# A change to a kernel

A Trainium2 kernel in Tile for eight cores. Each change is traced through the code before it is run; then its result is given, and at the end why.

## The reference

~~~python
import numpy as np
import jax
import jax.numpy as jnp
def _softmax(x, axis=-1):
    return jax.nn.softmax(x, axis=axis)
def _gelu(x):
    return jax.nn.gelu(x, approximate=True)
def _silu(x):
    return jax.nn.silu(x)
def _sigmoid(x):
    return jax.nn.sigmoid(x)
def _layernorm(x, axis=-1, eps=1e-05):
    m = jnp.mean(x, axis=axis, keepdims=True)
    v = jnp.var(x, axis=axis, keepdims=True)
    return (x - m) / jnp.sqrt(v + eps)
def _scatter_add(tgt, idx, src, axis=0):
    return tgt.at[idx].add(src)
def _segment_sum(src, seg, n):
    return jax.ops.segment_sum(src, seg, n)
kernel_name = 'mk_seq_postln_d1_jaxref_r8_d03870'
def setup_float32(seed: int=0):
    np.random.seed(seed)
    _w = jnp.asarray
    def _L0_attn_setup():
        import jax, jax.numpy as jnp
        import numpy as np
        import math
        D_MODEL = 128
        NUM_HEADS = 16
        HEAD = D_MODEL // NUM_HEADS
        EPS = 1e-05
        def _layernorm(x, w, b):
            mean = jnp.mean(x, axis=-1, keepdims=True)
            var = jnp.var(x, axis=-1, keepdims=True)
            return (x - mean) * w / jnp.sqrt(var + EPS) + b
        key = jax.random.key(0)
        ks = jax.random.split(key, 5)
        x = jax.random.normal(ks[0], (2, 256, D_MODEL), dtype=jnp.float32)
        wq = jax.random.uniform(ks[1], (NUM_HEADS, D_MODEL, HEAD), dtype=jnp.float32) * 0.02
        wk = jax.random.uniform(ks[2], (NUM_HEADS, D_MODEL, HEAD), dtype=jnp.float32) * 0.02
        wv = jax.random.uniform(ks[3], (NUM_HEADS, D_MODEL, HEAD), dtype=jnp.float32) * 0.02
        wo = jax.random.uniform(ks[4], (D_MODEL, D_MODEL), dtype=jnp.float32) * 0.02
        ln_w = jnp.ones((D_MODEL,), dtype=jnp.float32)
        ln_b = jnp.zeros((D_MODEL,), dtype=jnp.float32)
        return {'x': x, 'ln_w': ln_w, 'ln_b': ln_b, 'wq': wq, 'wk': wk, 'wv': wv, 'wo': wo}
    _L0_attn_in = _L0_attn_setup()
    def _L0_ffn_setup():
        import jax, jax.numpy as jnp
        import numpy as np
        ALPHA = 1.0
        key = jax.random.key(0)
        ks = jax.random.split(key, 7)
        B, S, IN, OUT = (8, 1024, 128, 128)
        RANK, DDIM, UDIM = (4, 100, 50)
        return {'hidden_states': jax.random.normal(ks[0], (B, S, IN), dtype=jnp.float32), 'W': jax.random.normal(ks[1], (OUT, IN), dtype=jnp.float32) * 0.02, 'b': jax.random.normal(ks[2], (OUT,), dtype=jnp.float32) * 0.02, 'lora_down': jax.random.normal(ks[3], (RANK, DDIM), dtype=jnp.float32) * 0.1, 'lora_up': jax.random.normal(ks[4], (UDIM, RANK), dtype=jnp.float32) * 0.1, 'down_aux': jax.random.normal(ks[5], (DDIM, IN), dtype=jnp.float32) * 0.03, 'up_aux': jax.random.normal(ks[6], (OUT, UDIM), dtype=jnp.float32) * 0.03}
    _L0_ffn_in = _L0_ffn_setup()
    _d = {'L0_attn_x': _L0_attn_in['x'], 'L0_attn_ln_w': _L0_attn_in['ln_w'], 'L0_attn_ln_b': _L0_attn_in['ln_b'], 'L0_attn_wq': _L0_attn_in['wq'], 'L0_attn_wk': _L0_attn_in['wk'], 'L0_attn_wv': _L0_attn_in['wv'], 'L0_attn_wo': _L0_attn_in['wo'], 'L0_ffn_W': _L0_ffn_in['W'], 'L0_ffn_b': _L0_ffn_in['b'], 'L0_ffn_lora_down': _L0_ffn_in['lora_down'], 'L0_ffn_lora_up': _L0_ffn_in['lora_up'], 'L0_ffn_down_aux': _L0_ffn_in['down_aux'], 'L0_ffn_up_aux': _L0_ffn_in['up_aux']}
    _x0 = _d['L0_attn_x']
    _d['L0_attn_x'] = jax.random.normal(jax.random.fold_in(jax.random.key(0), 1), (32, 256, 128), dtype=_x0.dtype)
    del _x0
    return _d
def reference_float32(L0_attn_x, L0_attn_ln_w, L0_attn_ln_b, L0_attn_wq, L0_attn_wk, L0_attn_wv, L0_attn_wo, L0_ffn_W, L0_ffn_b, L0_ffn_lora_down, L0_ffn_lora_up, L0_ffn_down_aux, L0_ffn_up_aux):
    def _L0_attn_ref(x, ln_w, ln_b, wq, wk, wv, wo):
        import jax, jax.numpy as jnp
        import numpy as np
        import math
        D_MODEL = 128
        NUM_HEADS = 16
        HEAD = D_MODEL // NUM_HEADS
        EPS = 1e-05
        def _layernorm(x, w, b):
            mean = jnp.mean(x, axis=-1, keepdims=True)
            var = jnp.var(x, axis=-1, keepdims=True)
            return (x - mean) * w / jnp.sqrt(var + EPS) + b
        y = _layernorm(x, ln_w, ln_b)
        seq_len = y.shape[-2]
        q = jnp.einsum('bsd,hde->bhse', y, wq)
        k = jnp.einsum('bsd,hde->bhse', y, wk)
        v = jnp.einsum('bsd,hde->bhse', y, wv)
        scores = jnp.einsum('bhse,bhte->bhst', q, k) / math.sqrt(HEAD)
        causal = jnp.triu(jnp.full((seq_len, seq_len), -jnp.inf, dtype=scores.dtype), k=1)
        scores = scores + causal
        weights = jax.nn.softmax(scores, axis=-1)
        attn = jnp.einsum('bhst,bhte->bshe', weights, v)
        attn = attn.reshape(*attn.shape[:-2], -1)
        out = attn @ wo
        return out + x
    def _L0_ffn_ref(hidden_states, W, b, lora_down, lora_up, down_aux, up_aux):
        import jax, jax.numpy as jnp
        import numpy as np
        ALPHA = 1.0
        lilora_weight = up_aux @ (lora_up @ (lora_down @ down_aux))
        base = jnp.einsum('bsi,oi->bso', hidden_states, W) + b
        delta = jnp.einsum('bsi,oi->bso', hidden_states, lilora_weight)
        return base + ALPHA * delta
    x = L0_attn_x
    x = _layernorm(x + _L0_attn_ref(x, L0_attn_ln_w, L0_attn_ln_b, L0_attn_wq, L0_attn_wk, L0_attn_wv, L0_attn_wo), axis=-1)
    x = _layernorm(x + _L0_ffn_ref(x, L0_ffn_W, L0_ffn_b, L0_ffn_lora_down, L0_ffn_lora_up, L0_ffn_down_aux, L0_ffn_up_aux), axis=-1)
    return x
_drawn_inputs = setup_float32
def setup_float32(seed=0):
    import zlib
    import numpy as np
    out = dict(_drawn_inputs(seed))
    spreads = {'L0_attn_ln_w': (1.0, 0.6), 'L0_attn_ln_b': (0.0, 0.8)}
    factors = {'L0_attn_wq': 8.0,
     'L0_attn_wk': 8.0,
     'L0_attn_wv': 8.0,
     'L0_attn_wo': 8.0,
     'L0_ffn_b': 8.553,
     'L0_ffn_lora_down': 3.965,
     'L0_ffn_lora_up': 4.372,
     'L0_ffn_down_aux': 3.672,
     'L0_ffn_up_aux': 4.074}
    for name, (base, spread) in spreads.items():
        noise = np.random.default_rng([zlib.crc32(name.encode()), seed]).standard_normal(out[name].shape)
        drawn = base * np.exp(spread * noise) if base else spread * noise
        out[name] = jnp.asarray(drawn.astype(out[name].dtype))
    for name, factor in factors.items():
        out[name] = (out[name] * factor).astype(out[name].dtype)
    return out
def setup_inputs():
    return {k: jnp.asarray(v).astype(jnp.bfloat16) for k, v in setup_float32(0).items()}
def reference(**inputs):
    out = reference_float32(**{k: v.astype(jnp.float32) for k, v in inputs.items()})
    return jax.tree.map(lambda v: v.astype(jnp.bfloat16), out)
~~~

## The kernel

This version passes the check below.

~~~python
import concourse.bass as bass
import concourse.tile as tile
from concourse import mybir
from concourse.libnrt import PhysicalAddress, logical_to_physical_core_id
from concourse.replica_groups import get_dma_mask_from_physical
F32 = mybir.dt.float32
BF16 = mybir.dt.bfloat16
AF = mybir.ActivationFunctionType
ALU = mybir.AluOpType
ENG = mybir.EngineType
P = 128
NB = 4
S = 256
D = 128
H = 16
E = 8
EPS = 1e-5
PAIRS = (False, True, True, False)
GROUPS = [list(range(8))]
REC_MIN, REC_MAX = 1e-33, 1e20
def input_shard_spec():
    return {}
def _route(arm):
    rank = arm.logical % 8
    root = logical_to_physical_core_id(arm.logical - rank, arm.node_id_4)
    pa = PhysicalAddress.from_phys(root, node_id=arm.node_id_4)
    mask = None if rank == 0 else get_dma_mask_from_physical(int(arm) % 128, root)
    return rank, pa, mask
ORDER = """
ident kz1 va2 ident2 cmat warm0 va0 hmj kz0 va1 warm1 va3 hm warm3 kz2 warm4 warm8 kz3 x0 a00st warm2 a01st r00ln
warm6 r00ex lnw lnwf wq wqs qzz2 xh00 r01ln warm7 r01ex xh01 warm5 wk wks lnb lnbf tpx01 qzz3 x1 a1st tpx00 warm9
warm10 xT00 r1ln xT01 wv r1ex mq00 mk00 warm11 nm1 q00 x2 k0v0_0 warm12 xh1 k0v2_0 z0 mq01 mv00 k0v1_0 x3 mk01 mv01
k0v3_0 warm13 q01 k0v2_1 wo z1 sc000 k0v3_1 k0v1_1 vaug00 a2st k0v0_1 warm14 pt000 tpx1 sc001 xT1 a3st mq1 pt001 mk1
pm000 sc010 k1 ffw vaug01@DVE r2ln kv1_1 q1 sc011 r2ex bbc pt010 nm2 nm3 pm001 kv0_1 xh2@DVE mv1 ff0 av000 vaug1
kv2_1 pt011 tpx2 sc012 ff1 pm010 kv3_1 z1h1 ff2 av001 xT2 pt012 xh3 sc013 ff3 z1h0 mq2 av010 pm011 pt013 q2 sc100
woc pm012 z1_2 mk2 ff4 pt100 sc101 z2_2 pm013 ff5 av012 z3_2 k2 pt101 av011 pm100 sc110 kv0_2 tpx3 av013 kv1_2 pt110
xT3 sc111 pm101 onw0 z0_2 mq3 mk3 pt111 mv2 sc112 kv2_2 q3 pm110 k3 tpw0 kv3_2 av100 pt112 oTw0 sc113 pm111 vaug2
kv2_3 zw0 pt113 av101 kv1_3 pm112 bw0st sc200 kv0_3 av111 zbw0 pt200 av110 pm113 z0_3 sc210 z2_3 av112 rbw0ln pt210
av113 pm200 sc201 z1_3 onw1 tp2w0 z3_3 rbw0ex pt201 sc211 zTw0 pm210 kv3_3 tpw1 mv3 uw0 pt211 oTw1 sc212 pm201 yw0
zw1 cw0st pt212 av200 sc213 pm211 vaug3 av210 rcw0ln bw1st pt213 av201 pm212 sc300 zbw1 av211 rcw0ex rbw1ln av212
pm213 pt300 yow0 tp2w1 sc310 zTw1 sndw0 av213 rbw1ex pt310 uw1 pm300 sc301 onw2 yw1 pt301 tpw2 pm310 sc311 oTw2
cw1st zw2 storew0 pt311 pm301 sc312 zbw2 av300 bw2st pt312 tp2w2 sc313 pm311 zTw2 av301 rbw2ln uw2 rcw1ln pm312 onw3
rbw2ex pt313 yw2 tpw3 av312 av310 oTw3 rcw1ex cw2st pm313 zw3 yow1@ACT av311 zbw3 rcw2ln av313 bw3st sndw1 rcw2ex
tp2w3 zTw3@ACT onw4 rbw3ln uw3 rbw3ex yow2@ACT tpw4 yw3 oTw4 cw3st zw4 sndw2 zbw4 rcw3ln bw4st rcw3ex tp2w4 storew1
zTw4@ACT yow3 rbw4ln flag1 uw4 rbw4ex sndw3 flag0 yw4 sndf cw4st storew2 rcw4ln rcw4ex yow4 sndw4 storew3 storew4
"""
class Plan:
    def __init__(self, pools):
        self.ops, self.writer, self.pools = [], {}, pools
    def op(self, name, eng, dur, fn, reads=(), writes=(), b=0, use=(), alloc=None, at=0, extra=0, bank=None, alt=None):
        o = dict(name=name, i=len(self.ops), eng=eng, dur=dur, fn=fn, b=b, at=at, extra=extra, alloc=alloc,
                 use=list(use) + ([alloc[1]] if alloc else []), reads=list(reads), writes=list(writes) + [name])
        o["bank"] = o["use"] if bank is None else [bank]
        o["alt"] = alt
        self.ops.append(o)
    def emit(self):
        by = {o["name"]: o for o in self.ops}
        for n in ORDER.split():
            n, _, other = n.partition("@")
            (by[n]["alt"][2] if other else by[n]["fn"])()
def exact(tc, nc, x_d, out, cp, scp, opp, msp, c):
    V, A, G, PE_ = nc.vector, nc.scalar, nc.gpsimd, nc.tensor
    AX = mybir.AxisListType.X
    def ct(shape, name, dt=BF16):
        return cp.tile(shape, dt, name="e_" + name)
    def ms(shape=(P, 512), dt=F32):
        return msp.tile(list(shape), dt, name="ms")
    def stats(src, mv, rs, st):
        for t in range(2):
            V.bn_stats(out=st[:, t, :], in_=src[:, t, :])
        for t in range(2):
            V.bn_aggr(out=mv[:, t, :], in_=st[:, t, :])
        V.tensor_scalar(out=rs[:], in0=mv[:, :, 1], scalar1=EPS, scalar2=None, op0=ALU.add)
        A.activation(out=rs[:], in_=rs[:], func=AF.Ln)
        A.activation(out=rs[:], in_=rs[:], func=AF.Exp, scale=-0.5)
    cm = ct([P, 2, S], "cm", F32)
    G.memset(cm[:], 0.0)
    G.affine_select(out=cm[:], in_=cm[:], pattern=[[P, 2], [-1, S]], compare_op=ALU.is_ge, fill=-3.0e38, base=0,
                    channel_multiplier=1)
    x, xh, xT = ct([P, 2, D], "x"), ct([P, 2, D], "xh"), ct([P, S], "xT")
    q, k = ct([P, S], "q"), ct([P, S], "k")
    mv, rs, st = ct([P, 2, 2], "mv", F32), ct([P, 2], "rs", F32), ct([P, 2, 6], "st", F32)
    mv1, rs1 = ct([P, 2, 2], "mv1", F32), ct([P, 2], "rs1", F32)
    sm, pr, pT = ct([P, 4, S], "sm", F32), ct([P, 4, S], "pr"), ct([P, 8, P], "pT")
    mx, rec = ct([P, 4, 1], "mx", F32), ct([P, 4, 1], "rec", F32)
    on, oT = ct([P, 2, H, E], "on"), ct([P, S], "oT")
    zb, zT, y, yo = ct([P, 2, D], "zb"), ct([P, 2, P], "zT"), ct([P, 2, D], "y", F32), ct([P, 2, D], "yo")
    kv, z, vaug = c["kv"], c["z"], c["vaug"]
    NBATCH = x_d.shape[0]
    with tc.For_i(0, NBATCH, 1) as b:
        nc.sync.dma_start(out=x[:], in_=x_d[bass.ds(b, 1)].rearrange("o (t p) d -> p (o t) d", p=P))
        stats(x, mv, rs, st)
        for t in range(2):
            V.tensor_scalar(out=xh[:, t, :], in0=x[:, t, :], scalar1=mv[:, t, 0:1], scalar2=rs[:, t:t + 1],
                            op0=ALU.subtract, op1=ALU.mult)
        tp = ms([P, 2, P], BF16)
        for t in range(2):
            PE_.transpose(tp[:, t, :], xh[:, t, :], c["ident"][:])
        V.tensor_scalar(out=xT[:], in0=tp[:].rearrange("p t s -> p (t s)"), scalar1=c["lnf"][:, 0:1],
                        scalar2=c["lnf"][:, 1:2], op0=ALU.mult, op1=ALU.add)
        qk = ms()
        PE_.matmul(qk[:, 0:S], lhsT=c["wqs"][:], rhs=xT[:], start=True, stop=True)
        PE_.matmul(qk[:, S:2 * S], lhsT=c["wks"][:], rhs=xT[:], start=True, stop=True)
        V.tensor_copy(out=q[:], in_=qk[:, 0:S])
        V.tensor_copy(out=k[:], in_=qk[:, S:2 * S])
        for j in range(4):
            r = slice(32 * j, 32 * j + 32)
            V.tensor_copy(out=kv[r, j, :], in_=k[r, :])
        for t in range(2):
            hs = slice(t * P, t * P + P)
            V.tensor_tensor(out=z[:, :, hs], in0=q[:, hs].unsqueeze(1).broadcast_to((P, 4, P)), in1=c["hm"][:],
                            op=ALU.mult)
        vp = ms()
        for t in range(2):
            PE_.matmul(vp[:, t * P:(t + 1) * P], lhsT=xT[:, t * P:(t + 1) * P], rhs=c["wvs"], start=True, stop=True)
        V.tensor_copy(out=vaug[:, :, :, 0:E], in_=vp[:, 0:S].rearrange("p (t h e) -> p t h e", t=2, h=H))
        for t in range(2):
            with tc.For_i(0, 4, 1) as j:
                sc = scp.tile([P, 2, 512], F32, name="sc")
                s4 = sc[:].rearrange("p a (b t) -> p (a b) t", b=2)
                for g in range(4):
                    PE_.matmul(s4[:, g, :], lhsT=z[:, g, t * P:(t + 1) * P],
                               rhs=kv[:, bass.ds(j, 1), :].rearrange("p o t -> p (o t)"), start=True, stop=True)
                V.tensor_tensor(out=sm[:], in0=s4, in1=cm[:, t:t + 1, :].broadcast_to((P, 4, S)), op=ALU.add)
                V.tensor_reduce(out=mx[:], in_=sm[:], axis=AX, op=ALU.max)
                V.tensor_tensor(out=sm[:], in0=sm[:], in1=mx[:].broadcast_to((P, 4, S)), op=ALU.subtract)
                A.activation(out=pr[:], in_=sm[:], func=AF.Exp)
                pp = ms([P, 8, P], BF16)
                for g in range(4):
                    for u in range(2):
                        PE_.transpose(pp[:, 2 * g + u, :], pr[:, g, u * P:(u + 1) * P], c["ident"][:])
                V.tensor_copy(out=pT[:], in_=pp[:])
                o = opp.tile([P, 4, E + 1], F32, name="o")
                for g in range(4):
                    for u in range(2):
                        PE_.matmul(o[:, g, :], lhsT=pT[:, 2 * g + u, :],
                                   rhs=vaug[:, u, bass.ds(4 * j + g, 1), :].rearrange("p o e -> p (o e)"),
                                   start=u == 0, stop=u == 1)
                V.reciprocal(out=rec[:], in_=o[:, :, E:E + 1])
                V.tensor_tensor(out=on[:, t, bass.ds(4 * j, 4), :], in0=o[:, :, 0:E],
                                in1=rec[:].broadcast_to((P, 4, E)), op=ALU.mult)
        tp = ms([P, 2, P], BF16)
        for t in range(2):
            PE_.transpose(tp[:, t, :], on[:, t, :, :].rearrange("p h e -> p (h e)"), c["ident"][:])
        V.tensor_copy(out=oT[:], in_=tp[:].rearrange("p t s -> p (t s)"))
        zp = ms([P, 2, D])
        for t in range(2):
            PE_.matmul(zp[:, t, :], lhsT=c["ident2"][:], rhs=x[:, t, :], start=True, stop=False)
            PE_.matmul(zp[:, t, :], lhsT=oT[:, t * P:(t + 1) * P], rhs=c["woc"][:], start=False, stop=True)
        V.scalar_tensor_tensor(out=zb[:], in0=mv[:, :, 0:1].broadcast_to((P, 2, D)), scalar=-2.0, in1=zp[:],
                               op0=ALU.mult, op1=ALU.add)
        stats(zp, mv1, rs1, st)
        tp = ms([P, 2, P], BF16)
        for t in range(2):
            PE_.transpose(tp[:, t, :], zb[:, t, :], c["ident"][:])
        V.tensor_copy(out=zT[:], in_=tp[:])
        up = ms([P, 2, D])
        for t in range(2):
            PE_.matmul(up[:, t, :], lhsT=zT[:, t, :], rhs=c["weT"][:], start=True, stop=True)
        for t in range(2):
            V.scalar_tensor_tensor(out=y[:, t, :], in0=up[:, t, :], scalar=rs1[:, t:t + 1], in1=c["bc"][:],
                                   op0=ALU.mult, op1=ALU.add)
        stats(y, mv1, rs1, st)
        V.tensor_tensor(out=yo[:], in0=y[:], in1=rs1[:].unsqueeze(2).broadcast_to((P, 2, D)), op=ALU.mult)
        nc.sync.dma_start(out=out[bass.ds(b, 1)].rearrange("o (t p) d -> p (o t) d", p=P), in_=yo[:])
def kernel(tc, ins, outs):
    nc = tc.nc
    out = outs[0]
    x_d = ins["L0_attn_x"]
    V, A, G, PE_ = nc.vector, nc.scalar, nc.gpsimd, nc.tensor
    with (
        tc.tile_pool(name="const", bufs=1) as cp,
        tc.psum_pool(name="sc", bufs=2) as scp,
        tc.psum_pool(name="op", bufs=1) as opp,
        tc.psum_pool(name="ms", bufs=3) as msp,
    ):
        def ct(shape, name, dt=BF16):
            return cp.tile(shape, dt, name=name)
        xs = ct([P, NB, 2, D], "xs")
        def load_x(*bs):
            for arm in tc.SwitchCoreId([ENG.SP], n=256):
                r0 = (arm.logical % 8) * NB
                for b in bs:
                    nc.sync.dma_start(out=xs[:, b], in_=x_d[r0 + b].rearrange(
                        "(p t) d -> p t d" if PAIRS[b] else "(t p) d -> p t d", t=2))
        def load_w(eng, n, t):
            eng.dma_start(out=t[:], in_=ins["L0_attn_" + n].rearrange("h d e -> d h e"))
        w3 = {n: ct([P, H, E], n) for n in ("wq", "wk", "wv")}
        lnw, lnb = ct([P, 1], "lnw"), ct([P, 1], "lnb")
        wo, W, ua = ct([P, D], "wo"), ct([P, D], "W"), ct([P, 50], "ua")
        da, ldT, luT = ct([100, D], "da"), ct([100, 4], "ldT"), ct([4, 50], "luT")
        bcol = ct([P, 1], "bcol")
        col = lambda a: a.rearrange("(p o) -> p o", o=1)
        with tc.manual_schedule(engines={ENG.SP, ENG.Activation}):
            load_x(0)
            A.preload_act_table_set("natural_log_exp_and_others")
            load_w(A, "wq", w3["wq"])
            nc.sync.dma_start(out=lnw[:], in_=col(ins["L0_attn_ln_w"]))
            load_w(nc.sync, "wk", w3["wk"])
            nc.sync.dma_start(out=lnb[:], in_=col(ins["L0_attn_ln_b"]))
            load_x(1)
            load_w(nc.sync, "wv", w3["wv"])
            load_x(2, 3)
            nc.sync.dma_start(out=wo[:], in_=ins["L0_attn_wo"][:, :])
            nc.sync.dma_start(out=da[:], in_=ins["L0_ffn_down_aux"][:, :])
            nc.sync.dma_start(out=ldT[:], in_=ins["L0_ffn_lora_down"].rearrange("r k -> k r"))
            nc.sync.dma_start(out=luT[:], in_=ins["L0_ffn_lora_up"].rearrange("u r -> r u"))
            nc.sync.dma_start(out=ua[:], in_=ins["L0_ffn_up_aux"][:, :])
            nc.sync.dma_start(out=W[:], in_=ins["L0_ffn_W"][:, :])
            nc.sync.dma_start(out=bcol[:], in_=col(ins["L0_ffn_b"]))
        pl = Plan({"sc": 2, "o": 1, "ms": 3})
        op = pl.op
        T = {}
        def ms(key, shape=(P, 512), dt=F32):
            T[key] = msp.tile(list(shape), dt, name="ms")
            return T[key]
        for n, t in (("x0", 2520), ("wq", 3420), ("lnw", 3400), ("wk", 4400), ("lnb", 4450), ("x1", 4600), ("wv", 5600),
                     ("x2", 6000), ("x3", 6400), ("wo", 6700), ("ffw", 9000)):
            op(n, "X" + n, 0, lambda: None, at=t)
        ones, ident, ident2 = ct([P, P], "ones"), ct([P, P], "ident"), ct([P, P], "ident2")
        hm = ct([P, 4, P], "hm")
        hmi = ct([P, 4, 32], "hmi", F32)
        hmj = ct([P, 4], "hmj", F32)
        qz = [ct([P, 4, S], f"qz{b}") for b in range(NB)]
        kvt = [ct([P, 4, S], f"kv{b}") for b in range(NB)]
        vaug = [ct([P, 2, H, E + 1], f"vaug{b}") for b in range(NB)]
        def c_ident():
            G.memset(ones[:], 1.0)
            G.affine_select(out=ident[:], in_=ones[:], pattern=[[1, P]], compare_op=ALU.is_equal,
                            fill=0.0, base=0, channel_multiplier=-1)
        op("ident", "POOL", 400, c_ident)
        op("hmj", "DVE", 200, lambda: V.tensor_reduce(out=hmj[:], in_=ident[:].rearrange("p (a g) -> p g a", g=4),
                                                      axis=mybir.AxisListType.X, op=ALU.add), reads=["ident"])
        op("hm", "DVE", 330, lambda: V.tensor_copy(out=hm[:], in_=hmj[:].unsqueeze(2).broadcast_to((P, 4, P))),
           reads=["hmj"])
        op("ident2", "DVE", 100, lambda: V.tensor_scalar(out=ident2[:], in0=ident[:], scalar1=2.0, scalar2=None,
                                                         op0=ALU.mult), reads=["ident"], b=1)
        for b in range(NB):
            e, eng, d = (V, "DVE", 541) if b < 2 else (G, "POOL", 881)
            op(f"kz{b}", eng, d, lambda b=b, e=e: e.memset(kvt[b][:], 0.0), b=b)
            if b > 1:
                op(f"qzz{b}", "POOL", 881, lambda b=b: G.memset(qz[b][:], 0.0), b=b)
            op(f"va{b}", "POOL", 300, lambda b=b: G.memset(vaug[b][:], 1.0), b=b)
        def warm(i):
            if i == 0:
                T["warm"] = opp.tile([P, 512], F32, name="o")
            PE_.matmul(T["warm"][:], lhsT=kvt[1][:, 0, 0:P], rhs=kvt[1][:, 0:2, :], start=True, stop=True)
        for i in range(15):
            op(f"warm{i}", "PE", 427 if i < 9 else 220, lambda i=i: warm(i), alloc=("o", "warm") if i == 0 else None,
               reads=["kz1"] if i == 0 else ["warm0"], use=["warm"], at=0 if i < 9 else 4700 + 450 * (i - 9))
        def rstd(nm, rs, reads, writes, b):
            op(nm + "ln", "ACT", 95, lambda: A.activation(out=rs, in_=rs, func=AF.Ln), reads=reads, b=b)
            op(nm + "ex", "ACT", 95, lambda: A.activation(out=rs, in_=rs, func=AF.Exp, scale=-0.5), reads=[nm + "ln"],
               writes=writes, b=b)
        def stats(nm, n, src, mv, rs, reads, use, b):
            st = ct([P, n, 6], f"st{nm}", F32)
            def f():
                for t in range(n):
                    V.bn_stats(out=st[:, t, :], in_=src(t))
                for t in range(n):
                    V.bn_aggr(out=mv[:, t, :], in_=st[:, t, :])
                V.tensor_scalar(out=rs, in0=mv[:, :, 1], scalar1=EPS, scalar2=None, op0=ALU.add)
            op(nm + "st", "DVE", 273 * n + 175, f, reads=reads, use=use, b=b)
        mv0 = ct([P, NB, 2, 2], "mv0", F32)
        rs0 = ct([P, NB, 2], "rs0", F32)
        for t in range(2):
            stats(f"a0{t}", 1, lambda _, t=t: xs[:, 0, t, :], mv0[:, 0, t:t + 1], rs0[:, 0, t:t + 1], ["x0"], (), 0)
            rstd(f"r0{t}", rs0[:, 0, t:t + 1], [f"a0{t}st"], [f"rs00{t}"], 0)
        for b in range(1, NB):
            stats(f"a{b}", 2, lambda t, b=b: xs[:, b, t, :], mv0[:, b], rs0[:, b], [f"x{b}"], (), b)
        for lo, hi in ((1, 2), (2, 4)):
            rstd(f"r{lo}", rs0[:, lo:hi], [f"a{b}st" for b in range(lo, hi)], [f"rs0{b}" for b in range(lo, hi)], lo)
        perm = lambda w: w.rearrange("d (j g) e -> d j e g", g=4)
        view = lambda t: t[:].rearrange("d (j e g) -> d j e g", j=4, g=4)
        wqs, wks, wvs = ct([P, P], "wqs"), ct([P, P], "wks"), w3["wv"][:].rearrange("p h e -> p (h e)")
        sc8 = 1.0 / (8.0 ** 0.5)
        lnf = ct([P, 2], "lnf", F32)
        op("lnwf", "POOL", 100, lambda: G.tensor_copy(out=lnf[:, 0:1], in_=lnw[:]), reads=["lnw"])
        op("lnbf", "POOL", 100, lambda: G.tensor_copy(out=lnf[:, 1:2], in_=lnb[:]), reads=["lnb"])
        op("wqs", "ACT", 200, lambda: A.mul(out=view(wqs), in_=perm(w3["wq"][:]), mul=sc8), reads=["wq"],
           alt=("DVE", 196, lambda: V.tensor_scalar(out=view(wqs), in0=perm(w3["wq"][:]), scalar1=sc8, scalar2=None,
                                                    op0=ALU.mult)))
        op("wks", "ACT", 200, lambda: A.copy(out=view(wks), in_=perm(w3["wk"][:])), reads=["wk"],
           alt=("DVE", 196, lambda: V.tensor_copy(out=view(wks), in_=perm(w3["wk"][:]))))
        cst, cmv = ct([P, 6], "cst", F32), ct([P, 2], "cmv", F32)
        woc, weT, bc = ct([P, D], "woc"), ct([P, D], "weT"), ct([P, D], "bc", F32)
        cmat, bbc = ct([P, P], "cmat"), ct([P, P], "bbc")
        op("cmat", "DVE", 100, lambda: V.tensor_scalar(out=cmat[:], in0=ident[:], scalar1=-1.0 / D, scalar2=None,
                                                       op0=ALU.add), reads=["ident"], b=1)
        op("bbc", "POOL", 250, lambda: G.tensor_copy(out=bbc[:], in_=bcol[:].broadcast_to((P, P))), reads=["ffw"], b=1)
        def f_woc():
            V.bn_stats(out=cst[:], in_=wo[:])
            V.bn_aggr(out=cmv[:], in_=cst[:])
            V.tensor_scalar(out=woc[:], in0=wo[:], scalar1=cmv[:, 0:1], scalar2=None, op0=ALU.subtract)
        op("woc", "DVE", 540, f_woc, reads=["wo"], b=1)
        a_sb, b_sb, uaT = ct([4, D], "a_sb"), ct([50, D], "b_sb"), ct([50, D], "uaT")
        def ff(i, e=None):
            cp = A.copy if e == "ACT" else V.tensor_copy
            if i == 0:
                ps = ms("ff")
                PE_.matmul(ps[0:4, 0:128], lhsT=ldT[:], rhs=da[:], start=True, stop=True)
                PE_.matmul(ps[0:50, 256:384], lhsT=ua[:], rhs=cmat[:], start=True, stop=True)
                return
            ps = T["ff"]
            if i == 1:
                cp(out=a_sb[:], in_=ps[0:4, 0:128])
                cp(out=uaT[:], in_=ps[0:50, 256:384])
            if i == 2:
                PE_.matmul(ps[0:50, 128:256], lhsT=luT[:], rhs=a_sb[:], start=True, stop=True)
            if i == 3:
                cp(out=b_sb[:], in_=ps[0:50, 128:256])
            if i == 4:
                PE_.matmul(ps[:, 384:512], lhsT=b_sb[:], rhs=uaT[:], start=True, stop=False)
                PE_.matmul(ps[:, 384:512], lhsT=W[:], rhs=cmat[:], start=False, stop=False)
                PE_.matmul(ps[:, 384:512], lhsT=ident[:], rhs=cmat[:], start=False, stop=True)
                PE_.matmul(ps[:, 0:128], lhsT=bbc[:], rhs=cmat[:], start=True, stop=True)
            if i == 5:
                cp(out=weT[:], in_=ps[:, 384:512])
                cp(out=bc[:], in_=ps[:, 0:128])
        for i, (e, d) in enumerate((("PE", 210), ("DVE", 400), ("PE", 110), ("DVE", 200), ("PE", 300), ("DVE", 400))):
            op(f"ff{i}", e, d, lambda i=i: ff(i), b=1,
               reads=["ffw", "ident", "cmat"] if i == 0 else [f"ff{i - 1}"] + ["bbc"] * (i == 4),
               alloc=("ms", "ff") if i == 0 else None, use=["ff"],
               alt=("ACT", d * 0.8, lambda i=i: ff(i, "ACT")) if e == "DVE" else None)
        def front0():
            xh, xT, q = ct([P, 2, D], "xh0"), ct([P, S], "xT0"), ct([P, S], "q0")
            kv, z = kvt[0], qz[0]
            for t in range(2):
                K = lambda n, t=t: f"{n}0{t}"
                ts = slice(t * P, t * P + P)
                op(K("xh"), "DVE", 223, lambda t=t: V.tensor_scalar(
                    out=xh[:, t, :], in0=xs[:, 0, t, :], scalar1=mv0[:, 0, t, 0:1], scalar2=rs0[:, 0, t:t + 1],
                    op0=ALU.subtract, op1=ALU.mult), reads=[K("rs0")])
                op(K("tpx"), "PE", 66, lambda t=t, K=K: PE_.transpose(ms(K("tpx"), [P, P], BF16)[:], xh[:, t, :], ident[:]),
                   reads=[K("xh"), "ident"], alloc=("ms", K("tpx")))
                op(K("xT"), "DVE", 255, lambda ts=ts, K=K: V.tensor_scalar(
                    out=xT[:, ts], in0=T[K("tpx")][:], scalar1=lnf[:, 0:1], scalar2=lnf[:, 1:2], op0=ALU.mult, op1=ALU.add),
                   reads=[K("tpx"), "lnwf", "lnbf"], use=[K("tpx")])
                def mq(ts=ts, K=K):
                    T[K("qk")] = scp.tile([P, 2, 512], F32, name="sc")
                    PE_.matmul(T[K("qk")][:, 0, 0:P], lhsT=wqs[:], rhs=xT[:, ts], start=True, stop=True)
                op(K("mq"), "PE", 66, mq, reads=[K("xT"), "wqs"], alloc=("sc", K("qk")), bank=K("bkq"))
                op(K("mk"), "PE", 66, lambda ts=ts, K=K: PE_.matmul(T[K("qk")][:, 1, 0:P], lhsT=wks[:], rhs=xT[:, ts],
                                                                  start=True, stop=True),
                   reads=[K("xT"), "wks", K("mq")], use=[K("qk")], bank=K("bkk"))
                op(K("mv"), "PE", 66, lambda ts=ts, K=K: PE_.matmul(ms(K("vp"))[:, 0:P], lhsT=xT[:, ts], rhs=wvs,
                                                                  start=True, stop=True),
                   reads=[K("xT"), "wv"], alloc=("ms", K("vp")))
                op(K("vaug"), "ACT", 158, lambda t=t, K=K: A.copy(
                    out=vaug[0][:, t, :, 0:E], in_=T[K("vp")][:, 0:P].rearrange("p (h e) -> p h e", h=H)),
                   reads=[K("mv"), "va0"], use=[K("vp")],
                   alt=("DVE", 198, lambda t=t, K=K: V.tensor_copy(
                       out=vaug[0][:, t, :, 0:E], in_=T[K("vp")][:, 0:P].rearrange("p (h e) -> p h e", h=H))))
                for j in range(4):
                    r = slice(32 * j, 32 * j + 32)
                    op(f"k0v{j}_{t}", "ACT", 158, lambda j=j, r=r, ts=ts, K=K: A.copy(out=kv[r, j, ts],
                                                                                  in_=T[K("qk")][r, 1, 0:P]),
                       reads=[K("mk"), "kz0"], use=[K("qk")], bank=K("bkk"))
                op(K("q"), "DVE", 198, lambda ts=ts, K=K: V.tensor_copy(out=q[:, ts], in_=T[K("qk")][:, 0, 0:P]),
                   reads=[K("mq")], use=[K("qk")], bank=K("bkq"))
                op(f"z{t}", "DVE", 335, lambda ts=ts: V.tensor_tensor(
                    out=z[:, :, ts], in0=q[:, ts].unsqueeze(1).broadcast_to((P, 4, P)), in1=hm[:], op=ALU.mult),
                   reads=[K("q"), "hm"])
        def front(b):
            xh, xT = ct([P, 2, D], f"xh{b}"), ct([P, S], f"xT{b}")
            q, k, kv, z = ct([P, S], f"q{b}"), ct([P, S], f"k{b}"), kvt[b], qz[b]
            nm = ct([P, 2], f"nm{b}", F32)
            K = lambda n: f"{n}{b}"
            xTv = xT[:].rearrange("f (p t) -> f t p", t=2) if PAIRS[b] else xT[:].rearrange("f (t p) -> f t p", t=2)
            def xhat():
                for t in range(2):
                    G.tensor_scalar(out=xh[:, t, :], in0=xs[:, b, t, :], scalar1=rs0[:, b, t:t + 1],
                                    scalar2=nm[:, t:t + 1], op0=ALU.mult, op1=ALU.add)
            op(K("nm"), "DVE", 75, lambda: V.scalar_tensor_tensor(
                out=nm[:], in0=mv0[:, b, :, 0], scalar=-1.0, in1=rs0[:, b], op0=ALU.mult, op1=ALU.mult),
               reads=[K("rs0")], b=b)
            def xhat_v():
                for t in range(2):
                    V.tensor_scalar(out=xh[:, t, :], in0=xs[:, b, t, :], scalar1=rs0[:, b, t:t + 1],
                                    scalar2=nm[:, t:t + 1], op0=ALU.mult, op1=ALU.add)
            op(K("xh"), "POOL", 842, xhat, reads=[K("nm")], b=b, alt=("DVE", 446, xhat_v))
            def tr():
                tp = ms(K("tpx"), [P, 2, P], BF16)
                for t in range(2):
                    PE_.transpose(tp[:, t, :], xh[:, t, :], ident[:])
            op(K("tpx"), "PE", 131, tr, reads=[K("xh"), "ident"], alloc=("ms", K("tpx")), b=b)
            op(K("xT"), "DVE", 330, lambda: V.tensor_scalar(
                out=xTv, in0=T[K("tpx")][:], scalar1=lnf[:, 0:1], scalar2=lnf[:, 1:2], op0=ALU.mult, op1=ALU.add),
               reads=[K("tpx"), "lnwf", "lnbf"], use=[K("tpx")], b=b)
            def proj(lo, w):
                def f():
                    qk = ms(K("qk")) if lo == 0 else T[K("qk")]
                    PE_.matmul(qk[:, lo:lo + S], lhsT=w[:], rhs=xT[:], start=True, stop=True)
                return f
            def mvv():
                vp = ms(K("vp"))
                for t in range(2):
                    PE_.matmul(vp[:, t * P:(t + 1) * P], lhsT=xT[:, t * P:(t + 1) * P], rhs=wvs,
                               start=True, stop=True)
            op(K("mq"), "PE", 131, proj(0, wqs), reads=[K("xT"), "wqs"], alloc=("ms", K("qk")), b=b)
            op(K("mk"), "PE", 131, proj(S, wks), reads=[K("xT"), "wks", K("mq")], use=[K("qk")], b=b)
            op(K("mv"), "PE", 131, mvv, reads=[K("xT"), "wv"], alloc=("ms", K("vp")), b=b)
            vdst = vaug[b][:, :, :, 0:E]
            vsrc = lambda: T[K("vp")][:, 0:S].rearrange("p (t h e) -> p t h e", t=2, h=H)
            ksrc = lambda: T[K("qk")][:, S:2 * S]
            qsrc = lambda: T[K("qk")][:, 0:S]
            op(K("vaug"), "DVE", 331, lambda: V.tensor_copy(out=vdst, in_=vsrc()), reads=[K("mv"), K("va")],
               use=[K("vp")], b=b, alt=("ACT", 264, lambda: A.copy(out=vdst, in_=vsrc())))
            op(K("k"), "DVE", 331, lambda: V.tensor_copy(out=k[:], in_=ksrc()), reads=[K("mk")], use=[K("qk")], b=b,
               alt=("ACT", 264, lambda: A.copy(out=k[:], in_=ksrc())))
            op(K("q"), "DVE", 331, lambda: V.tensor_copy(out=q[:], in_=qsrc()), reads=[K("mq")], use=[K("qk")], b=b,
               alt=("ACT", 264, lambda: A.copy(out=q[:], in_=qsrc())))
            for j in range(4):
                r = slice(32 * j, 32 * j + 32)
                op(K(f"kv{j}_"), "SP", 560, lambda j=j, r=r: nc.sync.dma_start(out=kv[r, j, :], in_=k[r, :]),
                   reads=[K("k"), K("kz")], extra=1700, b=b)
            if b == 1:
                for h in range(2):
                    hs = slice(h * P, h * P + P)
                    op(f"z1h{h}", "DVE", 335, lambda hs=hs: V.tensor_tensor(
                        out=z[:, :, hs], in0=q[:, hs].unsqueeze(1).broadcast_to((P, 4, P)), in1=hm[:], op=ALU.mult),
                       reads=[K("q"), "hm"], b=b)
            else:
                for g in range(4):
                    op(K(f"z{g}_"), "SP", 560, lambda g=g: nc.sync.dma_start(out=z[g::4, g, :], in_=q[g::4, :]),
                       reads=[K("q"), K("qzz")], extra=1700, b=b)
        def unit(b, h, i):
            U = lambda n: f"{n}{b}{h}{i}"
            pt = ct([P, 2, 4, P], U("pt"))
            def scores():
                sc = T[U("sc")] = scp.tile([P, 2, 512], F32, name="sc")
                for c in range(2):
                    j, t = (2 * i + c, 0) if h == 0 else (i, c)
                    PE_.matmul(sc[:, c, :], lhsT=kvt[b][:, j, t * P:(t + 1) * P],
                               rhs=qz[b][:, :, h * P:(h + 1) * P], start=True, stop=True)
            if b == 0:
                need = [f"z{h}"] + ([f"k0v{2 * i}_0", f"k0v{2 * i + 1}_0"] if h == 0 else [f"k0v{i}_0", f"k0v{i}_1"])
            else:
                need = ([f"z1h{h}"] if b == 1 else [f"z{g}_{b}" for g in range(4)]) + ([f"kv{2 * i}_{b}", f"kv{2 * i + 1}_{b}"] if h == 0 else [f"kv{i}_{b}"])
            op(U("sc"), "PE", 530, scores, reads=need, alloc=("sc", U("sc")), b=b)
            op(U("pt"), "ACT", 904, lambda: A.activation(out=pt[:].rearrange("p c g s -> p c (g s)"), in_=T[U("sc")][:],
                                                         func=AF.Exp), reads=[U("sc")], use=[U("sc")], b=b)
            def mask():
                dg = pt[:] if h == 0 else pt[:, 1]
                G.affine_select(out=dg, in_=dg, pattern=[[0, 2], [0, 4], [1, P]][h:], compare_op=ALU.is_ge,
                                fill=0.0, base=0, channel_multiplier=-1)
            op(U("pm"), "POOL", 579 if h else 1033, mask, reads=[U("pt")], b=b)
            def av():
                o = T[f"o{b}"]
                for g in range(4):
                    for c in range(2):
                        if h == 0:
                            hd = 4 * (2 * i + c) + g
                            PE_.matmul(o[:, 0, hd, :], lhsT=pt[:, c, g, :], rhs=vaug[b][:, 0, hd, :],
                                       start=True, stop=True)
                        else:
                            hd = 4 * i + g
                            PE_.matmul(o[:, 1, hd, :], lhsT=pt[:, c, g, :], rhs=vaug[b][:, c, hd, :],
                                       start=c == 0, stop=c == 1)
            def av0():
                T[f"o{b}"] = opp.tile([P, 2, H, E + 1], F32, name="o")
                av()
            first = h == 0 and i == 0
            op(U("av"), "PE", 225, av0 if first else av, reads=[U("pm")] + ([f"vaug{b}"] if b else ["vaug00", "vaug01"][:h + 1]) + ([] if first else [f"av{b}00"]),
               alloc=("o", f"o{b}") if first else None, use=[f"o{b}"], b=b)
        recs = ct([P, NB, 2, H, 1], "recs", F32)
        flag = ct([P, 2], "flag", F32)
        flags = ct([P, 8, 2], "flags", F32)
        fmm = ct([P, 2], "fmm", F32)
        waves = [(b, (0, 1)) for b in range(NB - 1)] + [(NB - 1, (0,)), (NB - 1, (1,))]
        got = [ct([P, 8, len(ts) * D], f"got{w}") for w, (b, ts) in enumerate(waves)]
        yos = [ct([P, len(ts), D], f"yo{w}") for w, (b, ts) in enumerate(waves)]
        def back(w, cc):
            b, ts = waves[w]
            n, t0 = len(ts), ts[0]
            K = lambda s: f"{s}w{w}"
            rec = recs[:, b, t0:t0 + n]
            on, oT = ct([P, n, H, E], K("on")), ct([P, n * P], K("oT"))
            zb, zT = ct([P, n, D], K("zb")), ct([P, n, P], K("zT"))
            mv, rs = ct([P, n, 2], K("mv"), F32), ct([P, n], K("rs"), F32)
            mv2, rs2 = ct([P, n, 2], K("mv2"), F32), ct([P, n], K("rs2"), F32)
            y, yo = ct([P, n, D], K("y"), F32), yos[w]
            def norm():
                o = T[f"o{b}"]
                V.reciprocal(out=rec, in_=o[:, t0:t0 + n, :, E:E + 1])
                V.tensor_tensor(out=on[:], in0=o[:, t0:t0 + n, :, 0:E], in1=rec.broadcast_to((P, n, H, E)), op=ALU.mult)
            op(K("on"), "DVE", 250 + 200 * n, norm, use=[f"o{b}"], b=b,
               reads=[f"av{b}{t}{i}" for t in ts for i in range(2 + 2 * t)])
            def tr1():
                tp = ms(K("tp"), [P, n, P], BF16)
                for t in range(n):
                    PE_.transpose(tp[:, t, :], on[:, t, :, :].rearrange("p h e -> p (h e)"), ident[:])
            op(K("tp"), "PE", 66 * n, tr1, reads=[K("on")], alloc=("ms", K("tp")), b=b)
            osrc = lambda: T[K("tp")][:].rearrange("p t s -> p (t s)")
            op(K("oT"), "DVE", 66 + 66 * n, lambda: V.tensor_copy(out=oT[:], in_=osrc()), reads=[K("tp")],
               use=[K("tp")], b=b, alt=("ACT", 51 + 107 * n, lambda: A.copy(out=oT[:], in_=osrc())))
            def mm_o():
                z = ms(K("z"), [P, n, P])
                for t in range(n):
                    PE_.matmul(z[:, t, :], lhsT=ident2[:], rhs=xs[:, b, ts[t], :], start=True, stop=False)
                    lt = oT[:].rearrange("f (p t) -> f t p", t=n)[:, t, :] if PAIRS[b] else oT[:, t * P:(t + 1) * P]
                    PE_.matmul(z[:, t, :], lhsT=lt, rhs=woc[:], start=False, stop=True)
            op(K("z"), "PE", 135 * n, mm_o, reads=[K("oT"), "ident2", "woc"], alloc=("ms", K("z")), b=b)
            op(K("zb"), "DVE", 65 + 135 * n, lambda: V.scalar_tensor_tensor(
                out=zb[:], in0=mv0[:, b, t0:t0 + n, 0:1].broadcast_to((P, n, D)), scalar=-2.0, in1=T[K("z")][:],
                op0=ALU.mult, op1=ALU.add), reads=[K("z")], use=[K("z")], b=b)
            stats(K("b"), n, lambda t: T[K("z")][:, t, :], mv, rs[:], [K("z")], [K("z")], b)
            rstd(K("rb"), rs[:], [K("b") + "st"], [K("rsb")], b)
            def tr2():
                tp2 = ms(K("tp2"), [P, n, P], BF16)
                for t in range(n):
                    PE_.transpose(tp2[:, t, :], zb[:, t, :], ident[:])
            op(K("tp2"), "PE", 66 * n, tr2, reads=[K("zb")], alloc=("ms", K("tp2")), b=b)
            op(K("zT"), "DVE", 66 + 66 * n, lambda: V.tensor_copy(out=zT[:], in_=T[K("tp2")][:]),
               reads=[K("tp2")], use=[K("tp2")], b=b,
               alt=("ACT", 51 + 107 * n, lambda: A.copy(out=zT[:], in_=T[K("tp2")][:])))
            def mm_f():
                u = ms(K("u"), [P, n, P])
                for j in range(n):
                    PE_.matmul(u[:, j, :], lhsT=zT[:, j, :], rhs=weT[:], start=True, stop=True)
            op(K("u"), "PE", 66 * n, mm_f, reads=[K("zT"), "ff5"], alloc=("ms", K("u")), b=b)
            def yf():
                for j in range(n):
                    V.scalar_tensor_tensor(out=y[:, j, :], in0=T[K("u")][:, j, :], scalar=rs[:, j:j + 1], in1=bc[:],
                                           op0=ALU.mult, op1=ALU.add)
            op(K("y"), "DVE", 263 * n, yf, reads=[K("u"), K("rsb")], use=[K("u")], b=b)
            stats(K("c"), n, lambda t: y[:, t, :], mv2, rs2[:], [K("y")], (), b)
            rstd(K("rc"), rs2[:], [K("c") + "st"], [K("rsc")], b)
            def fin():
                if n == 1:
                    V.tensor_scalar(out=yo[:, 0, :], in0=y[:, 0, :], scalar1=rs2[:, 0:1], scalar2=None, op0=ALU.mult)
                else:
                    V.tensor_tensor(out=yo[:], in0=y[:], in1=rs2[:].unsqueeze(2).broadcast_to((P, n, D)), op=ALU.mult)
            def fin_a():
                for j in range(n):
                    A.activation(out=yo[:, j, :], in_=y[:, j, :], func=AF.Copy, scale=rs2[:, j:j + 1])
            op(K("yo"), "DVE", 58 + 138 * n, fin, reads=[K("rsc")], b=b, alt=("ACT", 293 * n, fin_a))
            def send():
                for arm in tc.SwitchCoreId([ENG.Pool], n=256):
                    rank, pa, rmask = _route(arm)
                    if rank == 0:
                        cc.wait_entry_barrier(synchronizes=[got[w][:]])
                    else:
                        cc.remote_dma(got[w][:, rank, :], yo[:].rearrange("p j o -> p (j o)"),
                                      remote_sem=cc.sems[w], pid=pa.pnc, routing_id=pa.rid, dma_engine_mask=rmask)
            op(K("snd"), "POOL", 400, send, reads=[K("yo")], b=b, extra=1900)
            op(K("store"), "XDQ", 1456 if PAIRS[b] else 1456 * n, lambda: None, reads=[K("snd")], b=b)
        def f_flag(i):
            V.tensor_reduce(out=flag[:, i:i + 1], in_=recs[:].rearrange("p b t h o -> p (b t h o)"),
                            axis=mybir.AxisListType.X, op=(ALU.max, ALU.min)[i])
        for i in range(2):
            op(f"flag{i}", "DVE", 200, lambda i=i: f_flag(i), reads=[f"onw{w}" for w in range(len(waves))], b=NB - 1)
        def send_flag(cc):
            for arm in tc.SwitchCoreId([ENG.Pool], n=256):
                rank, pa, rmask = _route(arm)
                if rank == 0:
                    cc.wait_entry_barrier(synchronizes=[flags[:]])
                else:
                    cc.remote_dma(flags[:, rank, :], flag[:], remote_sem=cc.sems[len(waves)], pid=pa.pnc,
                                  routing_id=pa.rid, dma_engine_mask=rmask)
        op("sndf", "POOL", 400, lambda: send_flag(cc), reads=["flag0", "flag1"], b=NB - 1)
        nw = len(waves)
        with tc.collective(replica_groups=GROUPS, shared_outs=[g[:] for g in got] + [flags[:]], sems=nw + 1) as cc, \
                tc.manual_schedule(engines={ENG.PE, ENG.DVE, ENG.Activation, ENG.Pool}):
            front0()
            for b in range(1, NB):
                front(b)
            for b in range(NB):
                for h in range(2):
                    for i in range(2 + 2 * h):
                        unit(b, h, i)
            for w in range(nw):
                back(w, cc)
            pl.emit()
            for arm in tc.SwitchCoreId([ENG.Pool, ENG.SP, ENG.DVE], n=256):
                rank, pa, rmask = _route(arm)
                if rank == 0:
                    inc = sum(bin(get_dma_mask_from_physical(
                        logical_to_physical_core_id(arm.logical + r, arm.node_id_4), int(arm) % 128)).count("1")
                        for r in range(1, 8))
                    for w, (b, ts) in enumerate(waves):
                        if PAIRS[b]:
                            ov = out.rearrange("(r b) (p t) o -> b p r (t o)", b=NB, t=2)[b]
                            pieces = [(ov, yos[w][:].rearrange("p t o -> p (t o)"), got[w][:])]
                        else:
                            ov = out.rearrange("(r b) (t p) o -> b t p r o", b=NB, t=2)[b]
                            pieces = [(ov[t], yos[w][:, t - ts[0], :], got[w][:, :, (t - ts[0]) * D:(t - ts[0] + 1) * D])
                                      for t in ts]
                        for o_, mine, _ in pieces:
                            nc.sync.dma_start(out=o_[:, 0, :], in_=mine)
                        cc.wait_inc(cc.sems[w], inc, acquire=[got[w][:]])
                        for o_, _, theirs in pieces:
                            nc.sync.dma_start(out=o_[:, 1:8, :], in_=theirs[:, 1:8, :])
                    cc.wait_inc(cc.sems[nw], inc, acquire=[flags[:]])
                    V.tensor_copy(out=flags[:, 0, :], in_=flag[:])
                    V.tensor_reduce(out=fmm[:, 0:1], in_=flags[:, :, 0], axis=mybir.AxisListType.X, op=ALU.max)
                    V.tensor_reduce(out=fmm[:, 1:2], in_=flags[:, :, 1], axis=mybir.AxisListType.X, op=ALU.min)
                else:
                    V.tensor_copy(out=fmm[:], in_=flag[:])
        okay = ct([P, 2], "okay", F32)
        bad = ct([P, 1], "bad")
        nbad = ct([1, 1], "nbad", mybir.dt.int32)
        V.tensor_scalar(out=okay[:, 0:1], in0=fmm[:, 0:1], scalar1=REC_MAX, scalar2=None, op0=ALU.is_lt)
        V.tensor_scalar(out=okay[:, 1:2], in0=fmm[:, 1:2], scalar1=REC_MIN, scalar2=None, op0=ALU.is_gt)
        V.scalar_tensor_tensor(out=bad[:], in0=okay[:, 0:1], scalar=1.0, in1=okay[:, 1:2], op0=ALU.mult, op1=ALU.mult)
        bps = ms("bad")
        PE_.matmul(bps[0:1, 0:1], lhsT=bad[:], rhs=ones[:, 0:1], start=True, stop=True)
        V.tensor_scalar(out=nbad[:], in0=bps[0:1, 0:1], scalar1=-1.0, scalar2=float(P), op0=ALU.mult, op1=ALU.add)
        unsafe = nc.values_load(nbad[0:1, 0:1], min_val=0, max_val=P)
        with tc.If(unsafe > 0, preferred_fallthrough_block=False):
            exact(tc, nc, x_d, out, cp, scp, opp, msp, dict(
                ident=ident, ident2=ident2, hm=hm, lnf=lnf, wqs=wqs, wks=wks, wvs=wvs, woc=woc, weT=weT, bc=bc,
                kv=kvt[0], z=qz[0], vaug=vaug[0], ones=ones))
~~~

## The check

Each version is built for the chip and then run in the instruction-level simulator with its race detector on. The run must end, and the outputs must be finite and agree with the reference within bounds. A version can fail by a data race, a semaphore race, a deadlock, NaN or inf, wrong values, a read of memory that it has not written, or a refusal by the build. The simulator fills memory that was never written with NaN and refuses most reads of bytes that still belong to an earlier tile. Tile gives a tile its slot at its first write; tiles of one tag take their slots in the order in which the code first writes them, while other ready work may be reordered; a deadlock over slots is found when the kernel is built.

## Change 1, to the kernel above

~~~diff
--- before.py
+++ after.py
@@ -439,7 +439,7 @@
                 need = ([f"z1h{h}"] if b == 1 else [f"z{g}_{b}" for g in range(4)]) + ([f"kv{2 * i}_{b}", f"kv{2 * i + 1}_{b}"] if h == 0 else [f"kv{i}_{b}"])
             op(U("sc"), "PE", 530, scores, reads=need, alloc=("sc", U("sc")), b=b)
             op(U("pt"), "ACT", 904, lambda: A.activation(out=pt[:].rearrange("p c g s -> p c (g s)"), in_=T[U("sc")][:],
-                                                         func=AF.Exp), reads=[U("sc")], use=[U("sc")], b=b)
+                                                         func=AF.Exp, scale=30.0), reads=[U("sc")], use=[U("sc")], b=b)
             def mask():
                 dg = pt[:] if h == 0 else pt[:, 1]
                 G.affine_select(out=dg, in_=dg, pattern=[[0, 2], [0, 4], [1, P]][h:], compare_op=ALU.is_ge,
~~~

### Trace

1. The single hunk edits the `pt` op in `unit`: `func=AF.Exp` becomes `func=AF.Exp, scale=30.0`. It touches `T[U("sc")]` (two PSUM banks, tag `sc`), the bf16 tile `pt`, and the values of all 24 units per core (4 batches, 6 units each). No tag, shape, index, semaphore or ORDER name changes.

2. Is the operand legal? The Trainium skill's ScalarE page gives `out = func(scale * in + bias)` with an immediate scale. `rstd` already uses `scale=-0.5` on Exp. The function and table set stay the same, and the immediate adds no memory read. Legality closes.

3. Could timing or slots move? First unit `sc000`/`pt000`, middle `sc201`/`pt201`, last `sc313`/`pt313`: each still reads one `sc` tile and writes one `pt`, in ORDER's places. The same accesses exist, so neither race nor slot deadlock arises here.

4. What does the scale multiply? `wqs` already carries `sc8 = 1.0 / (8.0 ** 0.5)`, so the PSUM value is the reference score. The fast path now forms exp(30·score), with no maximum subtracted before it. Does normalisation cancel this? `rec` divides by the sum of the same exponentials; that gives a softmax of 30·score, not of score. The fast result is therefore a different function even where it is finite.

5. How large are the scores? The weights are 0.16·U: mean 0.08, variance about 0.0021. Layernorm output has a second moment near 2.05 + 0.64 = 2.7. The random-weight part of a q entry has variance 128·2.7·0.0021, about 0.73. The shared-mean part adds 0.08 times the sum of y; that sum varies by about 9 over tokens around a fixed offset of similar scale. A token with sum 25 has common entry 2, and its diagonal score from that part alone is 8·4/2.83, about 11. Across 8192 tokens and 16 heads such scores are to be expected.

6. Does the exponential overflow? ScalarE computes in fp32, where exp passes the finite range near 88.7, so a score above 2.96 suffices. A score of 11 gives an argument of 330. The ScalarE page maps +Inf to +Inf for exp; an argument this large has no finite fp32 value either. `pt` receives inf, at diagonal positions which the causal `affine_select` keeps.

7. Where does the inf go? `av` multiplies `pt` by `vaug`; the ones column gives inf. `V.reciprocal(out=rec, ...)` gives 0, and the next `tensor_tensor` multiplies an inf or NaN output by 0: NaN in `on`. It travels through `tp`, `z`, `y` and `yo` to the first store into `out`.

8. Does the guard answer this? `f_flag(1)` takes the minimum of `recs`, which is 0. Rank 0 collects every rank's pair in `flags` and reduces it. `fmm[:, 1:2]` at 0 fails `is_gt` against `REC_MIN`, so `bad` is 0 for that partition, `nbad` is positive, and `tc.If(unsafe > 0, ...)` enters `exact`. The flags themselves need no NaN: the ones-column sums have nonnegative terms, with masked entries filled by 0.0.

9. Would `exact` give the right final output? It subtracts `mx` before its own unscaled Exp, uses `cm` with finite `-3.0e38`, and normalises by its ones column. Head map 4j+g agrees with `perm`; `kvt[0]` keeps its zero blocks and `vaug[0]` its ones. `zp` opens its groups in sequence, and t=1's clearing of bits follows the completed t=0 group. The loop over `x_d.shape[0]` = 32 batches rewrites all of `out`. No wrong line appears; final outputs should be finite and near the reference.

10. Does that recovery erase the fault? The listed failures include NaN or inf, and step 7 puts both into intermediate tiles well before the guard is reached. Whether the simulator stops at an intermediate nonfinite value is not shown in the kernel. The masked fill in `exact`, finite where the reference uses `-jnp.inf`, is consistent with avoiding one but does not prove it.

11. Weighing: no race, hang or build fault is added. Inf in `pt` is certain from the input scale and comes before everything else. Silent wrong values are unlikely, since the flags force `exact`. The choice is between a stop on the inf and a pass through the fallback; the forecast is the former, held with moderate confidence because the fallback looks sound.

Verdict before the run: it produces NaN or inf (chance of passing: 42 in 100).

### Result

The version produced NaN or inf.

~~~text
concourse.bass_interp.WorkerFailure: Worker process crashed during simulation: 1 (exit code 1), 2 (exit code 1), 3 (exit code 1), 4 (exit code 1), 5 (exit code 1), 6 (exit code 1), 7 (exit code 1), 8 (exit code 1)
Worker 1 raised bass_rust.NonfiniteError: dt.float32@sc_1398_set:[[1024, 128], [1, 1024]]_acted has 7256 nonfinite elements, 5.535888671875%
(The other workers' errors are in this exception's `raised`, and on stderr.)
~~~

## Why change 1 failed

Another version passed the same check. Against the failing version:

~~~diff
--- before.py
+++ after.py
@@ -439,7 +439,7 @@
                 need = ([f"z1h{h}"] if b == 1 else [f"z{g}_{b}" for g in range(4)]) + ([f"kv{2 * i}_{b}", f"kv{2 * i + 1}_{b}"] if h == 0 else [f"kv{i}_{b}"])
             op(U("sc"), "PE", 530, scores, reads=need, alloc=("sc", U("sc")), b=b)
             op(U("pt"), "ACT", 904, lambda: A.activation(out=pt[:].rearrange("p c g s -> p c (g s)"), in_=T[U("sc")][:],
-                                                         func=AF.Exp, scale=30.0), reads=[U("sc")], use=[U("sc")], b=b)
+                                                         func=AF.Exp, bias=-40.0), reads=[U("sc")], use=[U("sc")], b=b)
             def mask():
                 dg = pt[:] if h == 0 else pt[:, 1]
                 G.affine_select(out=dg, in_=dg, pattern=[[0, 2], [0, 4], [1, P]][h:], compare_op=ALU.is_ge,
~~~

The `pt` activation with `func=AF.Exp, scale=30.0` evaluates exp(30·score), because `wqs` already holds `sc8`, and nothing subtracts a maximum first. The rule comes from arithmetic plus the message: fp32 exp leaves the finite range near 88.7, so any score above about 2.96 gives inf.

The message names a float32 `sc` value marked `_acted`, with 128 rows of 1024, the shape of an `sc` tile read by `pt`. Its 7256 nonfinite elements out of 131072 are 5.536%. The check stopped on the activation result, likely before `av` ran; all eight workers crashed, though only worker 1's error is printed.

`bias=-40.0` replaces the scale. It multiplies numerator and ones-column sum alike by exp(-40), which division by the sum removes, and moves overflow to scores near 128.7. That cures this fault; the `REC_MAX` and `REC_MIN` guard still covers out-of-range sums.

By the code, a row holding inf sums to inf, its reciprocal should be 0, `REC_MIN` fails and `exact` rewrites every batch with a maximum subtracted (not run). The cost would be the slow path. Whether a chip would recover this way is likewise not run; what the message shows is the check's stop.

The trace in hindsight. The forecast was right. Step 6 decided it: a threshold of 88.7/30, about 2.96, against scores that step 5 estimated to reach 11; the message's 5.5% nonfinite share confirms that scores pass the threshold, though not the figure of 11. Step 10's doubt, whether an intermediate nonfinite value stops the run, is settled: it does, at the float32 activation result. Step 9's recovery through `exact` was never reached and remains not run. Step 7's reciprocal of inf giving 0 also remains not run. Step 8's guard was not reached either.

To carry over. When the scale of an unshifted Exp is changed, compare the largest scaled argument with about 88.7 at the instruction itself: this check stops on a nonfinite activation result even where a later guard would recompute the output.
